# A change to a kernel

A Trainium2 kernel in Tile for eight cores. Each change is traced through the code before it is run; then its result is given, and at the end why.

## The inputs

From the reference program:

~~~python
kernel_name = 'mk_flamingo_gated_d1_seqx_r2_a8a510'
~~~

The reference program's inputs, by name, type and shape, before any split over the cores:

~~~text
x: bfloat16 [2, 2048, 512]
ctx_1024: bfloat16 [2, 154, 512]
g_xattn: bfloat16 [1]
g_ffn: bfloat16 [1]
L0_ffn_gate_w: bfloat16 [8, 512]
L0_ffn_expert_w: bfloat16 [8, 512, 512]
~~~

## The kernel

This version passes the check below.

~~~python
import contextlib
import numpy as np
import ml_dtypes
import concourse.bass as bass
from concourse import mybir
A = mybir.AluOpType
AF = mybir.ActivationFunctionType
AX = mybir.AxisListType
F32 = mybir.dt.float32
BF = mybir.dt.bfloat16
BIG = 1e30
R, T, C = 154, 2048, 512
NCH, W = 32, 64
S = R + NCH - 1
NU = 9
NG, FL = 14, 14
GF0 = [round(g * (S - FL) / (NG - 1)) for g in range(NG)]
RP = 160
EPS = 1e-5
PERM = np.concatenate([np.r_[0:39], np.r_[115:154], np.r_[39:115]])
def input_shard_spec():
    return {"x": ("core_a", None, None), "ctx_1024": ("core_a", None, None)}
def constants():
    k = {}
    k["ident"] = np.eye(128, dtype=np.float32)
    sel = np.zeros((4, 128, 2, NG, 128), np.float32)
    rowi = np.zeros((4, 128, FL), np.float32)
    for q in range(4):
        for g in range(NG):
            for u in range(NU):
                c = 8 * q + u - 1
                m = NU * g + u
                if c < 0:
                    rowi[q, m, :] = -1.0
                    continue
                sel[q, 64 + c, 0, g, m] = 1.0
                sel[q, 32 + (NCH - 1 - c), 1, g, m] = 1.0
                rowi[q, m, :] = GF0[g] + np.arange(FL) - c
    k["sel"] = sel.reshape(4, 128, 2 * NG * 128)
    k["rowi"] = rowi
    kill = np.zeros((64, 1), np.float32)
    kill[[0, 32], 0] = BIG
    k["kill"] = kill
    ones = np.zeros((24, 78), np.float32)
    ones[[3, 7, 11], :] = 1.0
    k["onesel"] = ones
    k["iota"] = np.broadcast_to(np.r_[PERM, -1, -1].astype(np.float32), (128, R + 2)).copy()
    s16 = np.zeros((16, 128), np.float32)
    sr = np.zeros((78, 10, 128), np.float32)
    for e in range(8):
        s16[e, 16 * e:16 * e + 16] = 1.0
        for m in range(10):
            for i in range(16):
                r = 16 * (m % 5) + i
                if r < (78, 76)[m // 5]:
                    sr[r, m, 16 * e + i] = 1.0
    k["sel16"] = s16
    k["selr"] = sr.reshape(78, 1280)
    return k
def kernel(tc, ins, outs):
    nc = tc.nc
    K = constants()
    bfc = lambda a: a.astype(ml_dtypes.bfloat16)
    d_ident = nc.inline_tensor(K["ident"], name="c_ident")
    d_sel = nc.inline_tensor(K["sel"], name="c_sel")
    d_rowi = nc.inline_tensor(K["rowi"], name="c_rowi")
    d_kill = nc.inline_tensor(K["kill"], name="c_kill")
    d_ones = nc.inline_tensor(bfc(K["onesel"]), name="c_ones")
    d_identb = nc.inline_tensor(bfc(K["ident"]), name="c_identb")
    d_iota = nc.inline_tensor(K["iota"], name="c_iota")
    es = contextlib.ExitStack()
    order = contextlib.ExitStack()
    order.enter_context(tc.manual_schedule())
    with es:
        P = es.enter_context(tc.sbuf_pool(name="main", bufs=1))
        pT = es.enter_context(tc.psum_pool(name="pT", bufs=2))
        pD = es.enter_context(tc.psum_pool(name="pD", bufs=3))
        early = contextlib.ExitStack()
        pE = early.enter_context(tc.psum_pool(name="pE", bufs=2))
        E0 = early.enter_context(tc.sbuf_pool(name="early", bufs=1))
        wave = contextlib.ExitStack()
        WV = wave.enter_context(tc.sbuf_pool(name="wave", bufs=1, side="right"))
        late = contextlib.ExitStack()
        L0 = late.enter_context(tc.sbuf_pool(name="late", bufs=1, side="right"))
        x = ins["x"][0]
        ctx = ins["ctx_1024"][0]
        pid = nc.sync.partition_id()
        q = pid % 4
        ORDER = (0, 3, 1, 2)
        xn, xT = {}, {}
        xv = x.rearrange("(n t p) c -> n p t c", p=128, t=4)
        def load_nat(n):
            xn[n] = E0.tile([128, 4, C], BF, name=f"xn{n}")
            for z in range(2):
                nc.sync.dma_start(out=xn[n][:, 2 * z:2 * z + 2, :], in_=xv[n][:, 2 * z:2 * z + 2, :])
        junk = P.tile([128, 512], BF, name="junk")
        nc.vector.memset(junk[:], 0.0)
        identb = P.tile([128, 128], BF, name="identb")
        nc.scalar.dma_start(out=identb[:], in_=d_identb[:])
        cx = [P.tile([78, C], BF, name="cx0"), P.tile([76, C], BF, name="cx1")]
        nc.scalar.dma_start(out=cx[0][0:39, :], in_=ctx[0:39, :])
        nc.scalar.dma_start(out=cx[0][39:78, :], in_=ctx[115:154, :])
        kill = P.tile([64, 1], F32, name="kill")
        nc.scalar.dma_start(out=kill[:], in_=d_kill[:])
        ident = P.tile([128, 128], F32, name="ident")
        ones24 = P.tile([24, 78], BF, name="ones24")
        nc.scalar.dma_start(out=ones24[:], in_=d_ones[:])
        load_nat(0)
        load_nat(3)
        nc.sync.dma_start(out=cx[1][:], in_=ctx[39:115, :])
        nc.sync.dma_start(out=ident[:], in_=d_ident[:])
        load_nat(1)
        load_nat(2)
        for n in (1, 2):
            xT[n] = E0.tile([128, 4, 512], BF, name=f"xT{n}")
            for k in range(4):
                nc.sync.dma_start_transpose(xT[n][:, k, :], x[n * 512:(n + 1) * 512, k * 128:(k + 1) * 128])
        xq = P.tile([128, 4, C], BF, name="xq")
        gw = P.tile([8, C], BF, name="gw")
        def load_q():
            nc.sync.dma_start(out=xq[:], in_=x.rearrange("(q b p) c -> q p b c", q=4, p=128)[bass.ds(q, 1)].rearrange("o p b c -> (o p) b c"))
            nc.sync.dma_start(out=gw[:], in_=ins["L0_ffn_gate_w"][:])
        wv = ins["L0_ffn_expert_w"].rearrange("(z e) d c -> z (e d) c", z=2)
        WTs = [L0.tile([128, 4, 2048], BF, name=f"WT{z}") for z in range(2)]
        wparts = iter([(z, k) for z in range(2) for k in range(4)])
        def load_w():
            z, k = next(wparts)
            nc.sync.dma_start_transpose(WTs[z][:, k, :], wv[z, :, k * 128:(k + 1) * 128])
        warm = P.tile([1, 1], F32, name="warm")
        nc.scalar.activation(warm[:], junk[0:1, 0:1], AF.Sqrt)
        pj = pE.tile([128, 512], F32, name="pj", bufs=1)
        def spin(n, to=None):
            for _ in range(n):
                nc.tensor.matmul((to or pj)[:], junk[:, 0:128], junk[:], start=True, stop=True)
        def transpose_x(n, t, eng):
            if n not in xT:
                xT[n] = E0.tile([128, 4, 512], BF, name=f"xT{n}")
            pt = pE.tile([128, 4, 128], BF, name="ptx")
            for k in range(4):
                nc.tensor.transpose(pt[:, k, :], xn[n][:, t, k * 128:(k + 1) * 128], identb[:])
            eng(xT[n][:, :, t * 128:(t + 1) * 128], pt[:])
            if n == 0 or t < 2:
                spin(1)
        dD = nc.dram_tensor("dD", [2, 4, 170, 512], F32)
        dDv = dD[:].rearrange("h n r c -> (h n) r c")
        big = E0.tile([8, 512], F32, name="big")
        nc.gpsimd.memset(big[:], BIG)
        for r0 in (0, 162):
            nc.gpsimd.dma_start(out=dDv[:, r0:r0 + 8, :].rearrange("a r c -> r a c"),
                                in_=big[:].unsqueeze(1).to_broadcast([8, 8, 512]))
        g2 = P.tile([128, 2], BF, name="g2")
        nc.gpsimd.dma_start(out=g2[:, 0:1], in_=ins["g_xattn"][:].unsqueeze(0).to_broadcast([128, 1]))
        nc.gpsimd.dma_start(out=g2[:, 1:2], in_=ins["g_ffn"][:].unsqueeze(0).to_broadcast([128, 1]))
        DR = WV.tile([128, S + 1, W + 1], F32, name="DR")
        Dk, rt = DR[0:64], DR[64:128]
        NB = 4
        mt = [P.tile([64, W + 1], F32, name=f"mt{i}") for i in range(NB)]
        nc.gpsimd.memset(Dk[:, 0:24, :], BIG)
        nc.gpsimd.memset(Dk[:, 161:S + 1, :], BIG)
        nc.gpsimd.tensor_copy(Dk[:, 0:S, 0:1], kill[:].unsqueeze(2).to_broadcast([64, S, 1]))
        nc.gpsimd.memset(mt[0][:], BIG)
        nc.gpsimd.memset(mt[0][0:1, 1:2], 0.0)
        nc.gpsimd.memset(mt[0][32:33, 1:2], 0.0)
        nc.gpsimd.memset(rt[:, 0, :], BIG)
        ctxTa = P.tile([128, 4, R + 1], BF, name="ctxTa")
        nc.gpsimd.memset(ctxTa[:, :, R:R + 1], 1.0)
        ctxTd = P.tile([128, 4, R], BF, name="ctxTd")
        augA = P.tile([24, R], BF, name="augA")
        augD = P.tile([24, R], BF, name="augD")
        cvs = {}
        def context_sums(b, nr, c0):
            Qc = E0.tile([78, 4], F32, name=f"Qc{b}")
            sq = E0.tile([78, C], BF, name="sq", bufs=2)
            nc.vector.memset(Qc[:], 0.0)
            nc.vector.memset(Qc[:, 1:2], 1.0)
            nc.scalar.activation(sq[0:nr, :], cx[b][:], AF.Square, accum_out=Qc[0:nr, 0:1])
            nc.scalar.activation(sq[0:nr, :], cx[b][:], AF.Copy, accum_out=Qc[0:nr, 2:3])
            cv = E0.tile([78, 24], BF, name=f"cv{b}")
            r1 = E0.tile([78, 4], F32, name=f"r1{b}")
            r2 = E0.tile([78, 4], F32, name=f"r2{b}")
            nc.gpsimd.tensor_copy(cv[:, 0:4], Qc[:])
            nc.gpsimd.tensor_tensor(r1[:], Qc[:], cv[:, 0:4], A.subtract)
            nc.gpsimd.tensor_copy(cv[:, 4:8], cv[:, 0:4])
            nc.gpsimd.tensor_copy(cv[:, 12:16], r1[:])
            nc.gpsimd.tensor_copy(cv[:, 8:12], cv[:, 0:4])
            nc.gpsimd.tensor_tensor(r2[:], r1[:], cv[:, 12:16], A.subtract)
            nc.gpsimd.tensor_copy(cv[:, 16:20], cv[:, 12:16])
            nc.gpsimd.tensor_copy(cv[:, 20:24], r2[:])
            cvs[b] = cv
        def context_t(b, nr, c0):
            pt = pT.tile([128, 4, 128], BF, name="pt", tag="t")
            for k in range(4):
                nc.tensor.transpose(pt[:, k, 0:nr], cx[b][:, k * 128:(k + 1) * 128], identb[0:nr, 0:nr])
            nc.scalar.copy(ctxTa[:, :, c0:c0 + nr], pt[:, :, 0:nr])
            nc.scalar.copy(ctxTd[:, :, c0:c0 + nr], pt[:, :, 0:nr][:, :, ::-1])
        def context_a(b, nr, c0):
            pa = pT.tile([24, 128], BF, name="pa", tag="t")
            nc.tensor.transpose(pa[:, 0:nr], cvs[b][0:nr, :], identb[0:nr, 0:nr])
            nc.scalar.copy(augA[:, c0:c0 + nr], pa[:, 0:nr])
            nc.scalar.copy(augD[:, c0:c0 + nr], pa[:, 0:nr][:, ::-1])
        BL = ((0, 78, 0), (1, 76, 78))
        taug, R2 = {}, {}
        def bn(st, ns, lo, hi):
            for i in range(lo, hi):
                nc.vector.bn_stats(st[:, i, :], xn[ns[i // 4]][:, i % 4, :])
        def act_bn(st, ns, tiles):
            k = len(tiles)
            sm = E0.tile([128, k, 2], F32, name="sm")
            for j, i in enumerate(tiles):
                for v, f in enumerate((AF.Copy, AF.Square)):
                    junk2 = E0.tile([128, C], BF, name="junk2", bufs=2)
                    nc.scalar.activation(junk2[:], xn[ns[i // 4]][:, i % 4, :], f, accum_out=sm[:, j, v:v + 1])
            t = tiles[0]
            sl = st[:, t:t + k, :]
            nc.gpsimd.tensor_scalar(sl[:, :, 1], sm[:, :, 0], 1.0 / C, None, A.mult)
            sq2 = E0.tile([128, k], F32, name="sq2")
            nc.gpsimd.memset(sl[:, :, 5], 0.0)
            nc.gpsimd.tensor_tensor(sq2[:], sl[:, :, 1], sm[:, :, 0], A.mult)
            nc.gpsimd.tensor_copy(sl[:, :, 4], sl[:, :, 1])
            nc.gpsimd.tensor_tensor(sl[:, :, 2], sm[:, :, 1], sq2[:], A.subtract)
        def stats(st, ns, between=None):
            Q = E0.tile([128, 8, 4], F32, name="Q", bufs=2)
            w = [E0.tile([128, 8], F32, name=f"w{i}", bufs=2) for i in range(5)]
            me, mo = st[:, :, 1], st[:, :, 4]
            nc.vector.tensor_tensor(w[1][:], me, mo, A.subtract)
            nc.vector.tensor_tensor(w[2][:], st[:, :, 2], st[:, :, 5], A.add)
            nc.vector.tensor_tensor(w[0][:], me, mo, A.add)
            nc.vector.scalar_tensor_tensor(w[1][:], w[1][:], 0.25, w[1][:], A.mult, A.mult)
            nc.vector.tensor_scalar(w[2][:], w[2][:], 1.0 / C, EPS, A.mult, A.add)
            nc.vector.tensor_scalar(Q[:, :, 2], w[0][:], -0.5, None, A.mult)
            nc.vector.tensor_tensor(w[2][:], w[2][:], w[1][:], A.add)
            nc.scalar.activation(w[4][:], w[2][:], AF.Sqrt)
            if between:
                between()
            nc.vector.tensor_scalar(w[1][:], w[2][:], -EPS, -256.0, A.add, A.mult)
            nc.vector.reciprocal(w[3][:], w[4][:])
            nc.vector.tensor_scalar(Q[:, :, 0], w[4][:], -0.5, None, A.mult)
            nc.vector.tensor_scalar(Q[:, :, 3], w[3][:], -2.0, None, A.mult)
            nc.vector.tensor_tensor(Q[:, :, 1], w[1][:], w[3][:], A.mult)
            V = E0.tile([128, 8, 24], BF, name="V", bufs=2)
            e1 = E0.tile([128, 8, 4], F32, name="e1", bufs=2)
            nc.vector.tensor_copy(V[:, :, 0:4], Q[:])
            nc.vector.tensor_tensor(e1[:], Q[:], V[:, :, 0:4], A.subtract)
            nc.vector.tensor_copy(V[:, :, 4:8], e1[:])
            nc.vector.tensor_tensor(V[:, :, 8:12], e1[:], V[:, :, 4:8], A.subtract)
            nc.vector.tensor_copy(V[:, :, 12:20], V[:, :, 0:8])
            nc.vector.tensor_copy(V[:, :, 20:24], V[:, :, 0:4])
            return Q, V
        def scale_rows(n):
            pr = pT.tile([78, 512], F32, name="pr", tag="t")
            nc.tensor.matmul(pr[:], ones24[:], taug[n][:], start=True, stop=True)
            return pr
        def keep_scale(n, pr):
            R2[n] = E0.tile([78, 512], F32, name=f"R2{n}")
            nc.scalar.copy(R2[n][:], pr[:])
        def rows_of(V, ns):
            for i, n in enumerate(ns):
                pv = pE.tile([24, 512], BF, name="pv", tag="ptx")
                for t in range(4):
                    nc.tensor.transpose(pv[:, t * 128:(t + 1) * 128], V[:, 4 * i + t, :], identb[:])
                taug[n] = E0.tile([24, 512], BF, name=f"taug{n}")
                (nc.vector.tensor_copy if n in (3, 1) else nc.scalar.copy)(taug[n][:], pv[:])
        def dots(b, h, n):
            _, nr, c0 = BL[b]
            cT = ctxTd if h == 0 else ctxTa
            m = n if h == 0 else 3 - n
            rv = (lambda ap: ap) if h == 0 else (lambda ap: ap[:, ::-1])
            pd = pD.tile([78, 512], F32, name="pd", tag="d")
            for k in range(4):
                nc.tensor.matmul(pd[0:nr, :], cT[:, k, c0:c0 + nr], rv(xT[m][:, k, :]), start=(k == 0), stop=False)
            return pd
        def dist(jobs, vec, pds=None):
            def front(i):
                b, h, n = jobs[i]
                _, nr, c0 = BL[b]
                au = augD if h == 0 else augA
                m = n if h == 0 else 3 - n
                rv = (lambda ap: ap) if h == 0 else (lambda ap: ap[:, ::-1])
                pd = pds[i] if pds else dots(b, h, n)
                if vec:
                    keep_scale(m, scale_rows(m))
                nc.tensor.matmul(pd[0:nr, :], au[:, c0:c0 + nr], rv(taug[m][:]), start=False, stop=True)
                dq = E0.tile([78, 512], F32, name="dq", bufs=3)
                if vec:
                    nc.vector.scalar_tensor_tensor(dq[0:nr, :], pd[0:nr, :], 0.0, rv(R2[m][0:nr, :]), A.min, A.mult)
                else:
                    dn = E0.tile([78, 512], F32, name="dn", bufs=3)
                    nc.scalar.activation(dn[0:nr, :], pd[0:nr, :], AF.Relu, scale=-1.0)
                    nc.gpsimd.tensor_tensor(dq[0:nr, :], dn[0:nr, :], rv(R2[m][0:nr, :]), A.mult)
                return dq
            def back(i, dq):
                b, h, n = jobs[i]
                nr = BL[b][1]
                de = E0.tile([78, 512], F32, name="de", bufs=3)
                nc.scalar.activation(de[0:nr, :], dq[0:nr, :], AF.Sqrt, scale=1.0 if vec else -1.0)
                if b == 0:
                    nc.scalar.dma_start(out=dD[h, n, 123:162, :], in_=de[39:78, :])
                    nc.scalar.dma_start(out=dD[h, n, 8:47, :], in_=de[0:39, :])
                else:
                    nc.scalar.dma_start(out=dD[h, n, 47:123, :], in_=de[0:76, :])
                if i % 2 == 1:
                    for g in range(2):
                        fetch(g, n, *((0, 39) if b == 0 else (39, 77)))
                    load_q() if b == 0 and n == 0 else load_w()
            q = []
            for i in range(len(jobs)):
                q.append(front(i))
                if i >= 1:
                    back(i - 1, q[i - 1])
            back(len(jobs) - 1, q[-1])
        def fetch(h, n, a, b):
            off = ((h * 4 + n) * 170 + 161 - a) * 512
            src = bass.AP(dD, off, [[512 + W, 8], [-512, b - a], [1, W]])
            l0 = 32 * h + 8 * n
            nc.sync.dma_start(out=Dk[l0:l0 + 8, 8 * n + a:8 * n + b, 1:W + 1], in_=src)
        rot = [31] + list(range(31))
        def step(s):
            m = mt[s % NB]
            nc.vector.tensor_tensor_scan(rt[:, s + 1, :], m[:], Dk[:, s, :], BIG, A.min, A.add)
            if s + 1 < S:
                m1 = mt[(s + 1) % NB]
                nc.vector.stream_shuffle(m1[:, 0:1], rt[:, s + 1, W:W + 1], rot)
                nc.vector.tensor_tensor(m1[:, 1:W + 1], rt[:, s + 1, 0:W], rt[:, s + 1, 1:W + 1], A.min)
            nc.vector.tensor_tensor(Dk[32:64, s, 0:W], rt[32:64, s + 1, 0:W], rt[32:64, s, 0:W], A.min)
            if s == 0:
                nc.vector.memset(Dk[32:33, 0, 0:1], 0.0)
        sts = [E0.tile([128, 8, 6], F32, name=f"st{i}") for i in range(2)]
        spin(8)
        context_sums(*BL[0])
        context_t(*BL[0])
        for t in range(4):
            transpose_x(0, t, nc.scalar.copy)
        bn(sts[0], (0, 3), 0, 8)
        transpose_x(3, 0, nc.scalar.copy)
        transpose_x(3, 1, nc.scalar.copy)
        context_a(*BL[0])
        def rest():
            for t in (2, 3):
                transpose_x(3, t, nc.vector.tensor_copy)
        Q0, V0 = stats(sts[0], (0, 3), rest)
        d0 = dots(0, 0, 0)
        d1 = dots(0, 1, 0)
        act_bn(sts[1], (1, 2), (0, 1))
        rows_of(V0, (0, 3))
        bn(sts[1], (1, 2), 2, 3)
        dist([(0, 0, 0), (0, 1, 0)], True, (d0, d1))
        act_bn(sts[1], (1, 2), (7,))
        bn(sts[1], (1, 2), 3, 7)
        context_sums(*BL[1])
        d0 = dots(0, 0, 1)
        d1 = dots(0, 1, 1)
        spin(3)
        Q1, V1 = stats(sts[1], (1, 2))
        step(0)
        context_t(*BL[1])
        rows_of(V1, (1, 2))
        step(1)
        dist([(0, 0, 1), (0, 1, 1)], True, (d0, d1))
        context_a(*BL[1])
        dist([(0, h, n) for n in (2, 3) for h in range(2)] + [(1, h, n) for n in range(4) for h in range(2)], False)
        load_w()
        for a, b in ((77, 115), (115, 161)):
            for n in range(4):
                for h in range(2):
                    fetch(h, n, a, b)
        d16 = nc.inline_tensor(bfc(K["sel16"]), name="c_sel16")
        dsr = nc.inline_tensor(bfc(K["selr"]), name="c_selr")
        sel16 = P.tile([16, 128], BF, name="sel16")
        nc.sync.dma_start(out=sel16[:], in_=d16[:])
        selr = P.tile([78, 10, 128], BF, name="selr")
        nc.sync.dma_start(out=selr[:], in_=dsr[:].rearrange("p (m c) -> p m c", m=10))
        early.close()
        X0 = es.enter_context(tc.sbuf_pool(name="products", bufs=1))
        pS = es.enter_context(tc.psum_pool(name="pS", bufs=1))
        pj = pS.tile([128, 512], F32, name="pj2")
        th = P.tile([128, 2], F32, name="th")
        nc.scalar.activation(th[:], g2[:], AF.Tanh)
        xqT = P.tile([128, 4, 512], BF, name="xqT")
        for b in range(4):
            pt = pT.tile([128, 4, 128], BF, name="ptq", tag="t")
            for k in range(4):
                nc.tensor.transpose(pt[:, k, :], xq[:, b, k * 128:(k + 1) * 128], identb[:])
            nc.scalar.copy(xqT[:, :, b * 128:(b + 1) * 128], pt[:])
        gT = P.tile([128, 4, 8], BF, name="gT")
        pg = pT.tile([128, 4, 8], BF, name="pg", tag="t")
        for k in range(4):
            nc.tensor.transpose(pg[:, k, :], gw[:, k * 128:(k + 1) * 128], identb[0:8, 0:8])
        nc.scalar.copy(gT[:], pg[:])
        mhalf = P.tile([128, 1], F32, name="mhalf")
        nc.gpsimd.memset(mhalf[:], -0.5)
        onesb = P.tile([128, 128], BF, name="onesb")
        nc.gpsimd.memset(onesb[:], 1.0)
        psg = pT.tile([128, 8], F32, name="psg", tag="t")
        for k in range(4):
            nc.tensor.matmul(psg[:], onesb[:], gT[:, k, :], start=(k == 0), stop=(k == 3))
        SG = P.tile([128, 8], F32, name="SG")
        nc.scalar.copy(SG[:], psg[:])
        iota = P.tile([128, R + 2], F32, name="iota")
        nc.gpsimd.dma_start(out=iota[:], in_=d_iota[:])
        XG = P.tile([128, 4, 8], F32, name="XG")
        px = pT.tile([128, 4, 8], F32, name="px", tag="t")
        for b in range(4):
            for k in range(4):
                nc.tensor.matmul(px[:, b, :], xqT[:, k, b * 128:(b + 1) * 128], gT[:, k, :], start=(k == 0), stop=(k == 3))
        nc.scalar.copy(XG[:], px[:])
        blocks = ((0, 78, 0), (1, 77, 78))
        CWd = nc.dram_tensor("CWd", [8, RP, C], BF)
        zero = L0.tile([3, 8, C], BF, name="zero")
        nc.gpsimd.memset(zero[:], 0.0)
        nc.gpsimd.dma_start(out=CWd[:, 78:80, :].rearrange("e i c -> i e c"), in_=zero[0:2])
        nc.gpsimd.dma_start(out=CWd[:, 157:160, :].rearrange("e i c -> i e c"), in_=zero[:])
        CG = [P.tile([nr, 16], BF, name=f"CG{b}") for b, nr, _ in blocks]
        tscale = P.tile([128, 1], F32, name="tscale")
        nc.gpsimd.memset(tscale[64:128, :], 1.0)
        nc.gpsimd.tensor_copy(tscale[0:76, :], th[0:76, 0:1])
        for b, nr, c0 in blocks:
            ts = th[0:nr, 0:1] if b == 0 else tscale[0:nr, :]
            pc = pT.tile([nr, 8], F32, name="pc", tag="t")
            for k in range(4):
                nc.tensor.matmul(pc[:], ctxTa[:, k, c0:c0 + nr], gT[:, k, :], start=(k == 0), stop=(k == 3))
            cg = P.tile([nr, 8], F32, name=f"cgf{b}")
            nc.scalar.mul(cg[:], pc[:], ts)
            nc.gpsimd.tensor_copy(CG[b][:, 0:8], cg[:])
            nc.gpsimd.tensor_tensor(CG[b][:, 8:16], cg[:], CG[b][:, 0:8], A.subtract)
        CWp = X0.tile([128, 10, 512], BF, name="CWp")
        XW = X0.tile([128, 4, 8, 512], BF, name="XW")
        for z in range(2):
            WT = WTs[z]
            for b, nr, c0 in blocks:
                ts = th[0:nr, 0:1] if b == 0 else tscale[0:nr, :]
                cwt = L0.tile([nr, 4, 512], BF, name=f"cwt{b}")
                for e in range(4):
                    pw = pD.tile([nr, 512], F32, name="pw", tag="d")
                    for k in range(4):
                        nc.tensor.matmul(pw[:], ctxTa[:, k, c0:c0 + nr], WT[:, k, e * 512:(e + 1) * 512], start=(k == 0), stop=(k == 3))
                    nc.scalar.mul(cwt[:, e, :], pw[:], ts)
                nc.gpsimd.dma_start(out=CWd[4 * z:4 * z + 4, 80 * b:80 * b + nr, :].rearrange("e i c -> i e c"), in_=cwt[:])
            for b in range(4):
                for e in range(4):
                    pw = pD.tile([128, 512], F32, name="pw", tag="d")
                    for k in range(4):
                        nc.tensor.matmul(pw[:], xqT[:, k, b * 128:(b + 1) * 128], WT[:, k, e * 512:(e + 1) * 512], start=(k == 0), stop=(k == 3))
                    nc.scalar.copy(XW[:, b, 4 * z + e, :], pw[:])
        for e in range(8):
            nc.gpsimd.dma_start(out=CWp[16 * e:16 * e + 16, :, :], in_=CWd[e].rearrange("(m i) c -> i m c", i=16))
        SW16 = P.tile([16, C], BF, name="SW16")
        nc.gpsimd.memset(SW16[0:8, :], 0.0)
        nc.gpsimd.dma_start(out=SW16[8:16, :], in_=CWd[:, 156, :])
        late.close()
        nc.scalar.activation(warm[:], th[0:1, 0:1], AF.Exp)
        for t in range(2, S):
            step(t)
        SR = es.enter_context(tc.sbuf_pool(name="search", bufs=1))
        sel = SR.tile([128, 2, NG, 128], F32, name="sel")
        nc.sync.dma_start(out=sel[:], in_=d_sel[bass.ds(q, 1), :, :].rearrange("o p (a g m) -> (o p) a g m", a=2, g=NG))
        rowi = P.tile([128, FL], F32, name="rowi")
        nc.sync.dma_start(out=rowi[:], in_=d_rowi[bass.ds(q, 1), :, :].rearrange("o p f -> (o p) f"))
        FH = FL // 2
        pH = wave.enter_context(tc.psum_pool(name="pH", bufs=1))
        H = [pH.tile([128, FH, W], F32, name=f"H{j}") for j in range(2)]
        jobs = []
        for g in range(NG):
            for j in range(2):
                f = GF0[g] + FH * j
                jobs.append((max(f + FH - 1, S - 1 - f), g, j, f))
        jobs.sort()
        cnt = [0, 0]
        for _, g, j, f in jobs:
            cnt[j] += 1
            nrev = DR[:, S - f - FH:S - f, 0:W][:, ::-1, ::-1]
            nc.tensor.matmul(H[j][:], sel[:, 0, g, :], DR[:, f + 1:f + 1 + FH, 1:W + 1], start=(cnt[j] == 1), stop=False)
            nc.tensor.matmul(H[j][:], sel[:, 1, g, :], nrev, start=False, stop=(cnt[j] == NG))
        hm = SR.tile([128, 2, W], F32, name="hm")
        for j in range(2):
            nc.vector.tensor_reduce(hm[:, j, :], H[j][:].rearrange("p f k -> p k f"), AX.X, A.min)
        hmin = SR.tile([128, W], F32, name="hmin")
        nc.vector.tensor_tensor(hmin[:], hm[:, 0, :], hm[:, 1, :], A.min)
        NM = NG * NU
        spin(4)
        p1 = pT.tile([W, 128], F32, name="p1", tag="t")
        nc.tensor.transpose(p1[:], hmin[:], ident[:])
        Eq = SR.tile([128, FL, W], BF, name="Eq")
        for j in range(2):
            nc.vector.tensor_tensor(Eq[:, FH * j:FH * j + FH], H[j][:], hmin[:].unsqueeze(1).to_broadcast([128, FH, W]), A.is_equal)
        nc.vector.tensor_tensor(Eq[:], Eq[:], rowi[:].unsqueeze(2).to_broadcast([128, FL, W]), A.mult)
        hx = SR.tile([128, W], F32, name="hx")
        nc.vector.tensor_reduce(hx[:], Eq[:].rearrange("p f k -> p k f"), AX.X, A.max)
        spin(8)
        p3 = pT.tile([W, 128], F32, name="p3", tag="t")
        nc.tensor.transpose(p3[:], hx[:], ident[:])
        spin(14)
        best = SR.tile([W, NU], F32, name="best")
        gu = lambda t: t[:, 0:NM].rearrange("p (g u) -> p g u", g=NG)
        nc.vector.tensor_reduce(best[:], gu(p1).rearrange("p g u -> p u g"), AX.X, A.min)
        win = SR.tile([W, NG, NU], F32, name="win")
        nc.vector.tensor_tensor(win[:], gu(p1), best[:].unsqueeze(1).to_broadcast([W, NG, NU]), A.is_equal)
        nc.vector.tensor_tensor(win[:], win[:], gu(p3), A.mult)
        hi = P.tile([W, NU], F32, name="hi")
        nc.vector.tensor_reduce(hi[:], win[:].rearrange("p g u -> p u g"), AX.X, A.max)
        sh = P.tile([W, NU], F32, name="sh")
        nc.vector.stream_shuffle(sh[:], hi[:], rot)
        lo = P.tile([W, NU], F32, name="lo")
        nc.vector.scalar_tensor_tensor(lo[:, 1:NU], sh[:, 1:NU], 1.0, hi[:, 1:NU], A.add, A.min)
        sx = P.tile([W, NU], F32, name="sx")
        nc.vector.tensor_copy(sx[0:1, 1:NU], sh[32:33, 0:NU - 1])
        nc.vector.tensor_copy(sx[32:33, 1:NU], sh[0:1, 1:NU])
        for k in (0, 32):
            nc.vector.scalar_tensor_tensor(lo[k:k + 1, 1:NU], sx[k:k + 1, 1:NU], 1.0, hi[k:k + 1, 1:NU], A.add, A.min)
        hl = P.tile([128, 2, 4], F32, name="hl")
        for m in range(2):
            for n, v in enumerate((hi, lo)):
                (nc.vector.tensor_copy if n else nc.scalar.copy)(
                    hl[W * m:W * m + W, n, :], v[:, 1:NU].rearrange("k (b m) -> k m b", m=2)[:, m, :])
        wave.close()
        TL = es.enter_context(tc.sbuf_pool(name="tail", bufs=3, side="right"))
        xout = TL.tile([128, 4, C], BF, name="xout", bufs=1)
        every = TL.tile([128, 4, 8, C], BF, name="every", bufs=1)
        pR = es.enter_context(tc.psum_pool(name="pR", bufs=2))
        D = [dict() for _ in range(4)]
        def path(b):
            ge = TL.tile([128, R + 2], BF, name="ge")
            M = TL.tile([128, R + 2], BF, name="M")
            nc.vector.tensor_scalar(ge[:], iota[:], hl[:, 1, b:b + 1], None, A.is_ge)
            nc.vector.scalar_tensor_tensor(M[:], iota[:], hl[:, 0, b:b + 1], ge[:], A.is_le, A.mult)
            pm = pT.tile([78, 2, 128], BF, name="pm", tag="t")
            for h in range(2):
                nc.tensor.transpose(pm[:, h, :], M[:, 78 * h:78 * h + 78], identb[:])
            Pn = TL.tile([78, 2, 128], BF, name="Pn", bufs=4)
            nc.scalar.copy(Pn[:], pm[:])
            D[b]["Pn"] = Pn
        def spread(b):
            Pn = D[b]["Pn"]
            Pr = TL.tile([128, 10, 128], BF, name="Pr")
            for m0, m1 in ((0, 4), (4, 8), (8, 10)):
                pr = pR.tile([128, 4, 128], F32, name="prr", tag="r")
                for m in range(m0, m1):
                    nc.tensor.matmul(pr[:, m - m0, :], selr[:, m, :], Pn[:, m // 5, :], start=True, stop=True)
                nc.scalar.copy(Pr[:, m0:m1, :], pr[:, 0:m1 - m0, :])
            D[b]["Pr"] = Pr
        def attend(b):
            Pn = D[b]["Pn"]
            pe = pD.tile([128, 512], F32, name="pe", tag="d")
            nc.tensor.matmul(pe[:], Pn[:, 0, :], cx[0][:], start=True, stop=False)
            nc.tensor.matmul(pe[:], Pn[0:76, 1, :], cx[1][:], start=False, stop=True)
            pl = pT.tile([128, 8], F32, name="pl", tag="t")
            nc.tensor.matmul(pl[:], ident[:], XG[:, b, :], start=True, stop=False)
            for v in range(2):
                nc.tensor.matmul(pl[:], Pn[:, 0, :], CG[0][:, 8 * v:8 * v + 8], start=False, stop=False)
                nc.tensor.matmul(pl[:], Pn[0:76, 1, :], CG[1][0:76, 8 * v:8 * v + 8], start=False, stop=(v == 1))
            y = TL.tile([128, 512], F32, name="y", bufs=4)
            nc.vector.scalar_tensor_tensor(y[:], pe[:], th[:, 0:1], xq[:, b, :], A.mult, A.add)
            bs = TL.tile([128, 6], F32, name="bs")
            nc.vector.bn_stats(bs[:], y[:])
            mv = TL.tile([128, 2], F32, name="mv")
            nc.vector.bn_aggr(mv[:], bs[:])
            ve = TL.tile([128, 1], F32, name="ve")
            nc.vector.tensor_scalar(ve[:], mv[:, 1:2], EPS, None, A.add)
            rs = TL.tile([128, 1], F32, name="rs")
            nc.gpsimd.tensor_tensor(rs[:], ve[:], mhalf[:], A.pow)
            nm = TL.tile([128, 1], F32, name="nm")
            nc.vector.tensor_scalar(nm[:], mv[:, 0:1], -1.0, None, A.mult)
            lg = TL.tile([128, 8], F32, name="lg")
            nc.vector.scalar_tensor_tensor(lg[:], SG[:], nm[:], pl[:], A.mult, A.add)
            top = TL.tile([128, 8], F32, name="top")
            nc.vector.max(top[:], lg[:])
            D[b].update(y=y, rs=rs, lg=lg, top=top, nm=nm)
        def route_a(b):
            d = D[b]
            nb = TL.tile([128, 1], F32, name="nb")
            nc.vector.scalar_tensor_tensor(nb[:], d["top"][:, 0:1], -1.0, d["rs"][:], A.mult, A.mult)
            ex = TL.tile([128, 8], F32, name="ex")
            nc.scalar.activation(ex[:], d["lg"][:], AF.Exp, bias=nb[:], scale=d["rs"][:])
            d["ex"] = ex
        def route_b(b):
            d = D[b]
            mx = TL.tile([128, 8], F32, name="mx")
            den = TL.tile([128, 1], F32, name="den")
            nc.vector.scalar_tensor_tensor(mx[:], d["lg"][:], d["top"][:, 1:2], d["ex"][:], A.is_ge, A.mult, accum_out=den[:])
            rd = TL.tile([128, 1], F32, name="rd")
            nc.vector.reciprocal(rd[:], den[:])
            rg = TL.tile([128, 1], F32, name="rg")
            nc.vector.scalar_tensor_tensor(rg[:], d["rs"][:], th[:, 1:2], rd[:], A.mult, A.mult)
            ae = TL.tile([128, 8], F32, name="ae")
            nc.vector.tensor_scalar(ae[:], mx[:], rg[:], None, A.mult)
            a16 = TL.tile([128, 16], BF, name="a16")
            nc.vector.tensor_copy(a16[:, 0:8], ae[:])
            nc.vector.tensor_scalar(a16[:, 8:16], ae[:], d["nm"][:], None, A.mult)
            pa = pT.tile([16, 128], BF, name="pa16", tag="t")
            nc.tensor.transpose(pa[:], a16[:], identb[:])
            aT = TL.tile([16, 128], BF, name="aT")
            nc.scalar.copy(aT[:], pa[:])
            pr = pT.tile([128, 128], F32, name="par", tag="t")
            nc.tensor.matmul(pr[:], sel16[:], aT[:], start=True, stop=True)
            Ar = TL.tile([128, 128], BF, name="Ar")
            nc.scalar.copy(Ar[:], pr[:])
            Dg = TL.tile([128, 8, 128], BF, name="Dg")
            aeb = TL.tile([128, 8], BF, name="aeb")
            nc.gpsimd.tensor_copy(aeb[:], ae[:])
            nc.gpsimd.tensor_tensor(Dg[:, 4:8, :], identb[:].unsqueeze(1).to_broadcast([128, 4, 128]),
                                    aeb[:, 4:8].unsqueeze(2).to_broadcast([128, 4, 128]), A.mult)
            for e in range(4):
                nc.scalar.mul(Dg[:, e, :], identb[:], ae[:, e:e + 1])
            d.update(aT=aT, Ar=Ar, Dg=Dg)
        def route_c(b):
            d = D[b]
            Pp = TL.tile([128, 10, 128], BF, name="Pp")
            nc.vector.tensor_tensor(Pp[:], d["Pr"][:], d["Ar"][:].unsqueeze(1).to_broadcast([128, 10, 128]), A.mult)
            d["Pp"] = Pp
        def mix_x(b):
            d = D[b]
            po = pD.tile([128, 512], F32, name="po", tag="d")
            for e in range(8):
                nc.tensor.matmul(po[:], d["Dg"][:, e, :], XW[:, b, e, :], start=(e == 0), stop=False)
            d["po"] = po
        def mix_c(b):
            d = D[b]
            nc.tensor.matmul(d["po"][:], d["aT"][:], SW16[:], start=False, stop=False)
            for m in range(10):
                nc.tensor.matmul(d["po"][:], d["Pp"][:, m, :], CWp[:, m, :], start=False, stop=(m == 9))
        def add(b):
            nc.vector.tensor_tensor(xout[:, b, :], D[b]["po"][:], D[b]["y"][:], A.add)
        for f, b in ((path, 0), (path, 1), (attend, 0), (spread, 0), (route_a, 0), (path, 2), (path, 3), (route_b, 0),
                     (attend, 1), (spread, 1), (route_a, 1), (route_c, 0), (mix_x, 0), (route_b, 1),
                     (attend, 2), (spread, 2), (route_a, 2), (mix_c, 0), (route_c, 1), (mix_x, 1), (route_b, 2),
                     (add, 0), (attend, 3), (spread, 3), (route_a, 3), (mix_c, 1), (route_c, 2), (mix_x, 2), (route_b, 3),
                     (add, 1), (mix_c, 2), (route_c, 3), (mix_x, 3), (add, 2), (mix_c, 3), (add, 3)):
            f(b)
        order.close()
        with tc.collective(replica_groups=[list(range(8))], shared_outs=[every[:, b] for b in range(4)], sems=4) as cc:
            for b in range(4):
                cc.remote_dma_broadcast_einops(every[:, b], xout[:, b, :], remote_sem=cc.sems[b], repeat="R p f -> S p R f")
            for b in range(4):
                cc.wait_inc(cc.sems[b], 16, acquire=[every[:, b]])
        for b in range(4):
            for n in range(2):
                ov = outs[0][n].rearrange("(q b p) c -> b p q c", q=4, p=128)
                nc.sync.dma_start(out=ov[b], in_=every[:, b, 4 * n:4 * n + 4, :])
~~~

## The check

Each version is built for the chip and then run in the instruction-level simulator with its race detector on. The run must end, and the outputs must be finite and agree with the reference within bounds. A version can fail by a data race, a semaphore race, a deadlock, NaN or inf, wrong values, a read of memory that it has not written, or a refusal by the build. The simulator fills memory that was never written with NaN and refuses most reads of bytes that still belong to an earlier tile. Tile gives a tile its slot at its first write; tiles of one tag take their slots in the order in which the code first writes them, while other ready work may be reordered; a deadlock over slots is found when the kernel is built.

## Change 1, to the kernel above

~~~diff
--- before.py
+++ after.py
@@ -294,20 +294,34 @@
                 de = E0.tile([78, 512], F32, name="de", bufs=3)
                 nc.scalar.activation(de[0:nr, :], dq[0:nr, :], AF.Sqrt, scale=1.0 if vec else -1.0)
                 if b == 0:
-                    nc.scalar.dma_start(out=dD[h, n, 123:162, :], in_=de[39:78, :])
-                    nc.scalar.dma_start(out=dD[h, n, 8:47, :], in_=de[0:39, :])
+                    dst = bass.AP(dD, ((h * 4 + n) * 170 + 8) * 512, [[115 * 512, 2], [512, 39], [1, 512]])
+                    nc.sync.dma_start(out=dst, in_=de[:].rearrange("(a p) c -> a p c", a=2))
                 else:
-                    nc.scalar.dma_start(out=dD[h, n, 47:123, :], in_=de[0:76, :])
+                    nc.sync.dma_start(out=dD[h, n, 47:123, :], in_=de[0:76, :])
                 if i % 2 == 1:
-                    for g in range(2):
-                        fetch(g, n, *((0, 39) if b == 0 else (39, 77)))
-                    load_q() if b == 0 and n == 0 else load_w()
+                    if b == 0 and n == 0:
+                        fetch_pair(0, 0)
+                        load_q()
+                    elif b == 0 and n == 1:
+                        fetch_pair(0, 1)
+                        load_w()
+                    else:
+                        if waiting:
+                            fetch_pair(*waiting.pop())
+                            load_w()
+                        waiting.append((b, n))
+            waiting = []
+            def fetch_pair(b, n):
+                for g in range(2):
+                    fetch(g, n, *((0, 39) if b == 0 else (39, 77)))
             q = []
             for i in range(len(jobs)):
                 q.append(front(i))
                 if i >= 1:
                     back(i - 1, q[i - 1])
             back(len(jobs) - 1, q[-1])
+            for w in waiting:
+                fetch_pair(*w)
         def fetch(h, n, a, b):
             off = ((h * 4 + n) * 170 + 161 - a) * 512
             src = bass.AP(dD, off, [[512 + W, 8], [-512, b - a], [1, W]])
~~~

### Trace

1. Diff hunk by hunk.
 - In `back`, the two b == 0 stores of `de` become one `nc.sync.dma_start` through a hand-built DRAM access pattern `dst`, with the source `de[:]` rearranged to [2, 39, 512].
 - The b == 1 store moves from `nc.scalar` to `nc.sync`.
 - The `i % 2 == 1` block calls `fetch_pair`, `load_q` or `load_w`. The third branch defers its pair by one through the list `waiting`.
 - `waiting = []` and `fetch_pair(b, n)` are added inside `dist`.
 - After the last `back`, a loop drains `waiting` with `fetch_pair(*w)`.
 - Touched: DRAM `dD`, SBUF tag `de` (bufs=3), `Dk` rows through `fetch`, and `WTs` through `load_w`.

2. DRAM side of the merged store. The offset is `((h * 4 + n) * 170 + 8) * 512`, so index a = 0 covers rows 8..46. With a = 1 the start is row 8 + 115 = 123, covering 123..161. The old stores put `de[0:39]` in 8:47 and `de[39:78]` in 123:162. Both halves agree in rows and in the 512 columns, and 161 is below 170. The DRAM addresses are right.

3. SBUF side of the merged store. `de` is [78, 512] and 78 = 2 × 39. The rearranged pattern steps 39 partitions in its first dimension and one partition in its second. Does a later dimension that steps whole partitions reach them? The Trainium skill's DMA page says that the DGE takes the partition from dimension 0 only and that such an SBUF-side pattern builds and mis-addresses on the chip. Whether the builder rewrites this pattern, or the simulator uses flat indexing, is not visible in the printed lines. This stays an open risk and is not a certain failure in the simulator.

4. Names and closures. `back` uses `waiting` and `fetch_pair`, which are bound in `dist` before the loop calls `back`. `fetch` is defined later in `kernel` but before any call to `dist`. `load_q` uses the outer `q`, while the list `q` belongs to `dist`. The names resolve.

5. Ordering of store and fetch. Could a fetch read `dD` before the store lands, since both now use the sync queue? The skill states that one queue does not order two DMAs. Both are traced Tile accesses to the tensor `dD`, one written through `dst` and the other read through `src`, and Tile derives the read-after-write wait from their access history. In the code the fetch of (b, n) comes after both stores h = 0 and h = 1: `back(i)` at odd i follows `back(i - 1)`. The order of tracing is correct, deferred or not. Reuse of `de` after three allocations is covered by the same tracking.

6. Coverage of `fetch`. Third call, jobs in pairs: (0,2), (0,3), (1,0), (1,1), (1,2), (1,3).
 - i = 1: `waiting` is empty, so only `append((0, 2))`.
 - i = 3: pops (0,2) and fetches it, then appends (0,3).
 - i = 5: fetches (0,3) and appends (1,0).
 - i = 7: fetches (1,0).
 - i = 9: fetches (1,1).
 - i = 11: fetches (1,2) and appends (1,3).
 - The drain fetches (1,3).
 All six pairs are fetched once. With (0,0) and (0,1) from the first two calls, every skew range 0..39 and 39..77 of `Dk` is filled. The later ranges 77..115 and 115..161 still come from the loop after `dist`. `step(0)` and `step(1)` are traced after the fetch of (0,0). They read rows 0 and 1. Lanes of n > 0 in those rows hold `BIG` from the memset of rows 0..23, because `8 * n + a` starts at 8 for n = 1. Nothing in the wavefront is left out by the delay.

7. Count of `load_w`. Does each member of `wparts` still get consumed? The iterator has 2 × 4 = 8 entries: (0,0), (0,1), (0,2), (0,3), (1,0), (1,1), (1,2), (1,3).
 - Before: first call 0 (it calls `load_q`), second call 1, third call 6, and the single `load_w()` after the third call 1. Total 8.
 - After: first call 0, second call 1. In the third call, i = 1 finds `waiting` empty and skips `load_w()`, while i = 3, 5, 7, 9 and 11 call it, giving 5. The drain loop calls only `fetch_pair(*w)`, giving 0. The single call after `dist` gives 1. Total 7.
 The seventh entry is (1, 2). Entry (1, 3) is never taken, so `WTs[1][:, 3, :]` has no transpose DMA.

8. Another writer of those bytes? `WTs` is written only in `load_w`. Its tiles come from pool `late`, bufs=1, on the right side. The only earlier right-side pool is `wave`, which stays open below it, so no earlier tile left data there. The 2048 BF columns of k = 3 in `WT1` stay unwritten.

9. Are they read? With z = 1, `nc.tensor.matmul(pw[:], ctxTa[:, k, c0:c0 + nr], WT[:, k, e * 512:(e + 1) * 512], ...)` runs k = 0..3. The k = 3 trip reads `WT[:, 3, 0:512]` as the moving operand for e = 0, and so on through e = 3. The `xqT` products read the same slice. Experts 4 to 7 read that unwritten slice for `pw`, from which `cwt`, `CWd` and `XW` are filled. This holds on every core and every schedule.

10. Remaining places. The b == 1 store on `nc.sync` is a plain legal HWDGE copy of 76 rows into 47:123. `load_q` is called once, at (0,0). No tile is added, so space does not change.

11. Weighing. The missing eighth weight load is certain: a matmul reads a slice of `WTs[1]` that nothing writes, and if the simulator lets the read through it shows as NaN. The split-partition source of step 3 is met earlier but is only possible. The forecast is a read of never-written memory, with NaN as the nearest other label.

Verdict before the run: it reads memory that it has not written, or goes out of bounds (chance of passing: 3 in 100).

### Result

The version read memory that it had not written, or went out of bounds.

~~~text
concourse.bass_interp.WorkerFailure: Worker process crashed during simulation: 1 (exit code 1), 2 (exit code 1), 3 (exit code 1), 4 (exit code 1), 5 (exit code 1), 6 (exit code 1), 7 (exit code 1), 8 (exit code 1)
Worker 1 raised ValueError: de_370: access pattern [[19968, 2], [9984, 2], [1, 9984]] at element offset 0, with 4-byte elements, spans bytes [0, 79872) of each partition, counted from the tensor's first byte there, but the tensor's bytes there are [0, 2048). On trn2 a run past the end does not wrap into the next partition: it lands on whatever is allocated after the tensor in the same one. Keep the access inside the tensor, or allocate one tensor that covers the whole range
(The other workers' errors are in this exception's `raised`, and on stderr.)
~~~

## Trying a fix

Step 3's risk is the fault: `de[:].rearrange(...)` gives a second 19968-element run (39 rows of 512), 79872 bytes in one partition against 2048. Two plain stores keep partitions in dimension 0. Step 7's hidden slip, seven `load_w` calls for eight parts, needs one in the drain.

~~~diff
--- before.py
+++ after.py
@@ -295,6 +295,6 @@
                 nc.scalar.activation(de[0:nr, :], dq[0:nr, :], AF.Sqrt, scale=1.0 if vec else -1.0)
                 if b == 0:
-                    dst = bass.AP(dD, ((h * 4 + n) * 170 + 8) * 512, [[115 * 512, 2], [512, 39], [1, 512]])
-                    nc.sync.dma_start(out=dst, in_=de[:].rearrange("(a p) c -> a p c", a=2))
+                    nc.sync.dma_start(out=dD[h, n, 123:162, :], in_=de[39:78, :])
+                    nc.sync.dma_start(out=dD[h, n, 8:47, :], in_=de[0:39, :])
                 else:
                     nc.sync.dma_start(out=dD[h, n, 47:123, :], in_=de[0:76, :])
@@ -323,4 +323,5 @@
             for w in waiting:
                 fetch_pair(*w)
+                load_w()
         def fetch(h, n, a, b):
             off = ((h * 4 + n) * 170 + 161 - a) * 512
~~~

Each store now reads 39 partitions of 512 elements through dimension 0, inside `de`, and stays on `nc.sync`. The drain is empty in the first two calls of `dist` and holds (1, 3) in the third, so `load_w` runs 1 + 6 + 1 = 8 times and `wparts` is not overrun. No tile is added. The remaining risk is the sync queue's order, since stores now wait there for `de`; each such wait is on work that needs nothing queued later. Chance of passing: 92 in 100.

The patched version passed the check.

The pass confirms the two hunks together; no run tested either alone, and the patched version was not run on a chip. Hunk 1 cures the access fault and gives up the merged store, while the stores stay on `nc.sync`. Hunk 2 supplies the eighth weight load; a further `load_w()` after the third `dist` would also do. The try names only "a second 19968-element run"; in fact each of the two runs, the first one too, spans 79872 bytes in its partition.

## Why change 1 failed

The SBUF side of such a DMA takes its partitions from dimension 0 only; later dimensions are counted inside one partition. The source of the merged store has the 39 rows in a later dimension, so the pattern runs past the 2048 bytes of `de` there, which is what the message refuses. By the Trainium skill's DMA page such a pattern builds, runs and mis-addresses, so a chip would store unrelated SBUF bytes into `dD`. Before the change, plain slices of `de` kept the rule. For the second fault: each entry of `wparts` needs its own `load_w()`.

The trace in hindsight. The label came true by another cause: step 11 rests it on the missing weight load, while the run stopped at the `de` source.

Step 3 raised the right pattern and the right rule, then closed on a guess. "is not a certain failure in the simulator" is false: the check rejects the pattern by its span in one partition. Step 11 repeats it with "is only possible"; it was certain. The result settles the doubt about flat indexing.

The count in step 7 holds on recount: 0 + 1 + 5 + 1 = 7 calls for 8 entries, so `WTs[1][:, 3, :]` stays unwritten in the failing version. The failing run showed nothing of that second fault. The patched version lacks it, since hunk 2 makes the count 8.

To carry over. When a DMA takes a rearranged or hand-built pattern of an SBUF tile, check that dimension 0 alone carries the partitions (a destination walked through a DGE shape register is exempt), and compare the bytes of the later dimensions with one partition's row of the tile.
